# A change to a kernel

A Trainium2 kernel in raw Bass. Each change is traced through the code before it is run; then its result is given, and at the end why.

## The inputs

The reference program's inputs, by name, type and shape:

~~~text
x: float32 [16, 256, 512]
ctx_2048: float32 [16, 256, 512]
L0_xattn_ssm_kernel: float32 [32, 512]
L0_xattn_D: float32 [32]
L0_ffn_router_w: float32 [512, 8]
L0_ffn_Wa: float32 [8, 512, 128]
L0_ffn_Wb: float32 [8, 128, 512]
~~~

## The kernel

This version passes the check below. Lines that stand in the diff are not repeated here, as marked.

~~~python
from contextlib import ExitStack
import concourse.bass as bass
from concourse import mybir
F32 = mybir.dt.float32
F32R = mybir.dt.float32r
ALU = mybir.AluOpType
ACT = mybir.ActivationFunctionType
AX_X = mybir.AxisListType.X
P = 128
B = 16
HD = 8
H = 32
L = 512
NB = L // P
HALF = 2
BH = B // HALF
CH = HD * BH
REC = 36 * BH
D4 = 3 * CH
D0 = D4 + CH // 2
QREC = REC + 3 * BH
CREC = CH + 3 * BH
NREC = NB * HALF
G = 4
NG = H // G
T = G * P
E = 8
# ... lines 28 to 49 stand in the diff
        def sem(name):
            return ctx.enter_context(nc.semaphore(name))
        def bank(name):
# ... lines 53 to 121 stand in the diff
        s_e, s_eu = sem("expert_done"), sem("expert_used")
# ... lines 123 to 134 stand in the diff
                if not before(g, s, G):
                    sp.wait_ge(s_x2, head(g, s - G) + 1)
# ... lines 137 to 169 stand in the diff
                    if convs and not (last and s + 2 >= G):
# ... lines 171 to 180 stand in the diff
        @block.gpsimd
        def _(pool):
            def power(out, base, done):
                nc.gpsimd.tensor_tensor(out, base, minus_half[:, 0:1], ALU.pow).then_inc(done, 1)
            def prep(g, s):
                h = head(g, s)
                pool.wait_ge(s_c[s % 2], 16 * loads(g, s, 2))
                if not before(g, s, 1):
                    pool.wait_ge(s_cd, h)
                c = c_in[:, s % 2]
                nc.gpsimd.tensor_tensor(csum4[:], c[:, :, 0:32], c[:, :, 32:64], ALU.add).then_inc(s_cs, 1)
                pool.wait_ge(s_cs, 3 * h + 1)
                nc.gpsimd.tensor_tensor(csum2[:], csum4[:, :, 0:16], csum4[:, :, 16:32], ALU.add).then_inc(s_cs, 1)
                pool.wait_ge(s_cs, 3 * h + 2)
# ... lines 195 to 201 stand in the diff
                q = qs[:, s % 2]
                for d in (1, 2, 3):
                    nc.gpsimd.tensor_tensor(q[:, :, (d - 1) * CH:d * CH], q[:, :, D0:D0 + CH],
                                            q[:, :, D0 + d * BH:D0 + d * BH + CH], ALU.add).then_inc(s_qs, 1)
                nc.gpsimd.tensor_tensor(q[:, :, D4:D0], q[:, :, D0:D0 + 32], q[:, :, D0 + 32:D0 + 64], ALU.add)\
# ... lines 207 to 213 stand in the diff
                    pool.wait_ge(s_rt, ROUTE * (g - 1) + 1)
                power(rlen[:, i:i + 1], nn2[:, i:i + 1], s_rl)
            nc.gpsimd.memset(minus_half[:], -0.5).then_inc(s_half, 1)
            nc.gpsimd.memset(half[:], 0.5).then_inc(s_half, 1)
            nc.gpsimd.memset(comb_t[:].bitcast(F32), 0.0).then_inc(s_sel, 1)
# ... lines 219 to 229 stand in the diff
            run(pool, group)
        @block.scalar
        def _(act):
            def q_out(g, s):
                h = head(g, s)
                act.wait_ge(s_qT, h + 1)
                if not before(g, s, 2):
                    act.wait_ge(s_wt, NB * (h - 1))
# ... lines 238 to 277 stand in the diff
        def _(pe):
            def transpose_blocks(out, block_of, done):
                for n in range(NB):
                    turned = pe.matmul(out[:, n * P:(n + 1) * P], block_of(n), ident, start=(n == 0),
                                       stop=(n == NB - 1), is_transpose=True, skip_group_check=True)
                turned.then_inc(done, 1)
            def turn_q(g, s):
                h = head(g, s)
                pe.wait_ge(s_qn, h + 1)
                if not before(g, s, 2):
                    pe.wait_ge(s_x2, h - 1)
                transpose_blocks(t_ps, lambda n: qn[:, n * P:(n + 1) * P], s_qT)
# ... lines 290 to 421 stand in the diff
                if r == 0:
                    dve.wait_ge(s_qs, NB * (h + 1))
                    if not before(g, s, 1):
                        dve.wait_ge(s_sum, SUMS * h)
                for f in range(HALF):
                    n = r * HALF + f
                    weighted = nc.vector.tensor_tensor(w[:, n, :], y_ps[r % 2][f][:, 0:REC], qs[:, s % 2, n, 0:REC], ALU.mult)
                weighted.then_inc(s_wt, 1)
            def sum_pairs(g, s):
                h = head(g, s)
                a = w[:, :, D0:REC]
                a2 = a.rearrange("p n (t c) -> p n t c", t=2)
                first = SUMS * h
                def add(out, in0, in1, after):
                    if after:
                        dve.wait_ge(s_sum, first + after)
# ... lines 438 to 453 stand in the diff
                h, i = head(g, s), s % G
                dve.wait_ge(s_att, h + 1)
                if not before(g, s, G):
# ... lines 457 to 482 stand in the diff
                def step(ins):
                    done[0] += 1
                    ins.then_inc(s_rt, 1)
                    dve.wait_ge(s_rt, first + done[0])
                dve.wait_ge(s_rt, first + 1)
                step(nc.vector.tensor_reduce(red[:, 0], lg[:, 0], AX_X, ALU.max))
                step(nc.vector.tensor_tensor(lg[:, 1], lg[:, 0], wide(red[:, 0]), ALU.subtract))
                step(nc.vector.scalar_tensor_tensor(lg[:, 2], lg[:, 1], 0.0, lower, ALU.is_ge, ALU.mult))
                step(nc.vector.tensor_reduce(red[:, 1], lg[:, 2], AX_X, ALU.max))
                step(nc.vector.tensor_tensor(lg[:, 3], lg[:, 2], wide(red[:, 1]), ALU.is_equal))
                step(nc.vector.scalar_tensor_tensor(lg[:, 4], lg[:, 3], -HUGE, lg[:, 1], ALU.mult, ALU.add))
                step(nc.vector.tensor_reduce(red[:, 2], lg[:, 4], AX_X, ALU.max))
                step(nc.vector.tensor_tensor(lg[:, 5], lg[:, 4], wide(red[:, 2]), ALU.is_equal))
                step(nc.vector.tensor_tensor(lg[:, 2], lg[:, 5], lower, ALU.mult))
# ... lines 497 to 554 stand in the diff
    import concourse.bacc as bacc
    from concourse.bass_utils import run_bass_kernel_spmd
    x_t = np.asarray(x).reshape(HALF, BH, H, HD, L).transpose(2, 0, 3, 1, 4).reshape(H, P, L)
    c = np.asarray(ctx_2048).reshape(HALF, BH, H, HD, NB, P)[..., ::-1].transpose(2, 5, 4, 0, 3, 1)
    c_t = np.concatenate([c, c[:, :, :, :, 0:3]], axis=4).reshape(H, P, NREC * CREC)
    consts = np.concatenate([np.eye(P, dtype=np.float32),
                             np.tile(np.arange(E, 0, -1, dtype=np.float32), (P, 1))], axis=1)
    select = np.zeros((40, E, P), np.float32)
    for e in range(E):
        select[e, e] = select[32 + e, e] = 1.0
    ins = {"x_t": x_t, "c_t": c_t, "taps": np.asarray(L0_xattn_ssm_kernel), "skip": np.asarray(L0_xattn_D).reshape(H, 1),
           "w_r": np.asarray(L0_ffn_router_w), "w_a": np.asarray(L0_ffn_Wa), "w_b": np.asarray(L0_ffn_Wb),
           "consts": consts, "select": select}
    nc = bacc.Bacc("TRN2", target_bir_lowering=False, num_devices=1)
    arrays, args = {}, []
    for name, a in ins.items():
        a = np.ascontiguousarray(a)
        arrays[f"in_{name}_dram"] = a
        args.append(nc.dram_tensor(f"in_{name}_dram", a.shape, mybir.dt.from_np(a.dtype), kind="ExternalInput").ap())
    args.append(nc.dram_tensor("out_dram", [H, P, L], F32, kind="ExternalOutput").ap())
    build(nc, *args)
    r = run_bass_kernel_spmd(nc, [arrays], core_ids=[0])
    got = np.asarray(r.results[0]["out_dram"]).reshape(H, HALF, HD, BH, L)
    return np.ascontiguousarray(got.transpose(1, 3, 0, 2, 4).reshape(B, H * HD, L))
~~~

## The check

Each version is built for the chip and then run in the instruction-level simulator with its race detector on. The run must end, and the outputs must be finite and agree with the reference within bounds. A version can fail by a data race, a semaphore race, a deadlock, NaN or inf, wrong values, a read of memory that it has not written, or a refusal by the build. The simulator fills memory that was never written with NaN and refuses most reads of bytes that still belong to an earlier tile.

## Change 1, to the kernel above

~~~diff
--- before.py
+++ after.py
@@ -28,22 +28,30 @@
 RANK = 128
 EPS = 1e-5
 HUGE = 3.0e38
-USES = E + G
 PAD = P + L
-STEPS = [[], [("T", 0)], [("T", 1)], [("T", 2)],
-         [("T", 3), ("L", 0)], [("R", 0)], [("S", 0)], [("S", 1), ("S", 2)],
-         [("S", 3)], [("S", 4)], [("S", 5)], [("S", 6), ("S", 7)],
-         [("O", 0)], [("O", 1)], [("O", 2)], [("O", 3)]]
+PARTS = [(0, 0), (0, 1), (1, 0)]
+TH = T // 2
+USES = 2 * (E + 2)
+STEPS = [[], [("T", 0), ("K", 0)], [("T", 1), ("K", 1)], [("T", 2)],
+         [("T", 3), ("L", 0)], [], [("R", 0)], [("S", 0), ("S", 1), ("S", 2)],
+         [("S", 3), ("S", 4), ("S", 5)], [("S", 6), ("S", 7), ("K", 2)], [("O", (0, 0)), ("K", 3)], [("O", (0, 1))],
+         [("O", (1, 0)), ("O", (1, 1))], [("S", 8), ("S", 9), ("S", 10)], [("S", 11), ("S", 12)],
+         [("S", 13), ("S", 14), ("S", 15)]]
+SPILL = [[("O", (2, 0))], [("O", (2, 1))], [("O", (3, 0))], [], [], [("O", (3, 1))]] + 10 * [[]]
 def head(g, s):
     return g * G + s
 def loads(g, s, ring):
     return g * (G // ring) + s // ring + 1
 def before(g, s, n):
     return isinstance(g, int) and head(g, s) < n
+def use_hidden(n):
+    return n // E * (E + 2) + n % E
+def use_output(i):
+    return i // 2 * (E + 2) + E + i % 2
 SUMS = 10
 ROUTE = 17
 def build(nc, x_t, c_t, taps, skip, w_r, w_a, w_b, consts, select, out_t):
-    padded = nc.dram_tensor("padded_taps", [H, PAD], F32, kind="Internal").ap()
+    padded = [nc.dram_tensor(f"padded_taps_{part}", [H, PAD], F32, kind="Internal").ap() for part in ("high", "low")]
     with ExitStack() as ctx:
         def sb(name, shape, dt=F32):
             return ctx.enter_context(nc.sbuf_tensor(name, shape, dt))
@@ -53,69 +61,75 @@
             return ctx.enter_context(nc.psum_tensor(name, [P, 512], F32))
         cst = sb("cst", [P, P + E])
         ident, preference = cst[:, 0:P], cst[:, P:P + E]
-        sel_f = sb("sel_f", [40, E, P])
         sel = sb("sel", [40, E, P], F32R)
         minus_half = sb("minus_half", [P, G])
-        wa = sb("wa", [P, NB, E, RANK])
+        wa = [sb(f"wa{k}", [P, NB, E, RANK], F32R) for k in range(2)]
         wb = sb("wb", [P, E, L])
-        wr = sb("wr", [P, NB, E])
-        kp = sb("kp", [H, PAD])
+        wr_f = sb("wr_f", [P, NB, E])
+        wr = [sb(f"wr{k}", [P, NB, E], F32R) for k in range(2)]
         skips = sb("skips", [H, 1])
         x_in = sb("x_in", [P, G, L])
         c_in = sb("c_in", [P, 2, NREC, CREC])
-        toep = sb("toep", [P, 2, L])
+        toep = [sb(f"toep{k}", [P, 2, L], F32R) for k in range(2)]
         csum4 = sb("csum4", [P, NREC, CH // 2])
         csum2 = sb("csum2", [P, NREC, CH // 4])
         half = sb("half", [P, NREC, BH])
         csum1 = sb("csum1", [P, NREC, BH])
         csum = sb("csum", [P, NREC, BH])
         cdiff = sb("cdiff", [P, NREC, CH])
-        pair = sb("pair", [P, 2, NREC, REC])
+        prod = sb("prod", [P, NREC, REC])
+        pair = [sb(f"pair{k}", [P, 2, NREC, REC], F32R) for k in range(2)]
+        kpp = [pair[k][0:H, 1].rearrange("p n c -> p (n c)")[:, 0:PAD] for k in range(2)]
         qn = sb("qn", [P, L])
         qs = sb("qs", [P, 2, NREC, QREC])
         w = sb("w", [P, NREC, REC])
-        u = sb("u", [P, NREC, CH])
         att = sb("att", [P, NREC, CH])
-        stat1 = sb("stat1", [P, 6])
-        mom1, mean1, dev1 = sb("mom1", [P, 2, 5]), sb("mean1", [P, 2]), sb("dev1", [P, 2])
+        kp = w[0:H].rearrange("p n c -> p (n c)")[:, 0:PAD]
+        junk = sb("junk", [P, L])
+        total1, nmean1, dev1 = sb("total1", [P, 2]), sb("nmean1", [P, 2]), sb("dev1", [P, 2])
         ve1 = sb("ve1", [P, 2])
         rstd1 = sb("rstd1", [P, 2])
         x2 = sb("x2", [P, G, L])
-        stat2 = sb("stat2", [P, 6])
-        mom2, mean2, dev2 = sb("mom2", [P, G, 5]), sb("mean2", [P, G]), sb("dev2", [P, G])
+        total2, nmean2, dev2 = sb("total2", [P, G]), sb("nmean2", [P, G]), sb("dev2", [P, G])
         ve2 = sb("ve2", [P, G])
         rstd2 = sb("rstd2", [P, G])
         nn = sb("nn", [P, G])
         nn2 = sb("nn2", [P, G])
         rlen = sb("rlen", [P, G])
         xn = sb("xn", [P, 2, L])
-        xn_t = sb("xn_t", [P, NB, T])
+        xn_t = [sb(f"xn_t{k}", [P, NB, T], F32R) for k in range(2)]
         res = sb("res", [P, G, L])
         lg = sb("lg", [P, 6, G, E])
         red = sb("red", [P, 6, G])
         ex = sb("ex", [P, G, E])
         comb = sb("comb", [P, G, E])
         comb_t = sb("comb_t", [40, T], F32R)
-        cw = sb("cw", [P, 2, T])
-        hs = sb("hs", [P, E, T])
+        cw = sb("cw", [P, 2, TH])
+        hs = sb("hs", [P, E, TH])
+        wa_f = hs[:].rearrange("p e t -> p (e t)")
+        sel_f = res[0:40].rearrange("p i l -> p (i l)")[:, 0:E * P]
         y_ps = [[bank(f"y{i}{f}") for f in range(HALF)] for i in range(2)]
         t_ps = bank("t_ps")
         m_ps = bank("m_ps")
         e_ps = [bank("e0"), bank("e1")]
         s_const, s_w, s_taps = sem("const_loaded"), sem("weights_loaded"), sem("taps_loaded")
-        s_pad0, s_padd, s_padw = sem("pad_zeroed"), sem("skip_added"), sem("padded_written")
+        s_pad0, s_padd, s_padw = sem("pad_zeroed"), sem("padded_steps"), sem("padded_written")
+        s_stage, s_wah, s_wal = sem("weights_staged"), sem("weights_high"), sem("weights_low")
+        s_wb = sem("output_weights_loaded")
         s_x = [sem(f"x_loaded{i}") for i in range(G)]
         s_c = [sem(f"c_loaded{i}") for i in range(2)]
         s_t = [sem(f"toep_loaded{i}") for i in range(2)]
         s_sel, s_selr, s_half = sem("comb_rows_zeroed"), sem("select_rounded"), sem("minus_half_ready")
-        s_bn, s_mo1, s_ve1, s_rstd1 = sem("stats1"), sem("meanvar1"), sem("var_eps1"), sem("rstd1_ready")
+        s_mo1, s_dev1, s_ve1, s_rstd1 = sem("mean_steps1"), sem("deviations1"), sem("var_eps1"), sem("rstd1_ready")
         s_cs, s_csum, s_cd, s_pair = sem("channel_sum_steps"), sem("channel_sum"), sem("channel_diff"), sem("pairs_ready")
+        s_prod, s_ph = sem("products"), sem("pairs_high")
         s_qn, s_qT, s_qev, s_qs = sem("q_normed"), sem("q_transposed"), sem("q_evacuated"), sem("q_sums")
         s_y, s_wt = sem("conv_done"), sem("weighted")
         s_sum, s_att = sem("sum_steps"), sem("att_transposed")
-        s_x2, s_bn2, s_mo2, s_ve2 = sem("x2_ready"), sem("stats2"), sem("meanvar2"), sem("var_eps2")
+        s_x2, s_mo2, s_dev2, s_ve2 = sem("x2_ready"), sem("mean_steps2"), sem("deviations2"), sem("var_eps2")
         s_rs2, s_nn0, s_nn, s_rl = sem("rstd2_ready"), sem("length_part"), sem("squared_length"), sem("rlength_ready")
-        s_res, s_xn, s_xT, s_xev = sem("residual_kept"), sem("xn_ready"), sem("xn_transposed"), sem("xn_evacuated")
+        s_res, s_xn, s_xT, s_xev = sem("residual_kept"), sem("xn_ready"), sem("xn_transposed"), sem("xn_high")
+        s_xlo = sem("xn_low")
         s_lg, s_rt, s_ex = sem("logits"), sem("routing_steps"), sem("exp_done")
         s_cT, s_cH, s_cL = sem("combine_transposed"), sem("combine_high"), sem("combine_low")
         s_cb, s_cc = sem("combine_spread"), sem("combine_copied")
@@ -123,12 +137,13 @@
         s_out = [sem(f"stored{i}") for i in range(G)]
         block = ctx.enter_context(nc.Block())
         def run(eng, group):
-            group(0, convs=True, experts=False, last=False)
-            group(1, convs=True, experts=True, last=False)
+            group(0, convs=True, experts=False, spill=False, last=False)
+            group(1, convs=True, experts=True, spill=False, last=False)
             with eng.Fori(2, NG - 1) as g:
-                group(g, convs=True, experts=True, last=False)
-            group(NG - 1, convs=True, experts=True, last=True)
-            group(NG, convs=False, experts=True, last=True)
+                group(g, convs=True, experts=True, spill=True, last=False)
+            group(NG - 1, convs=True, experts=True, spill=True, last=True)
+            group(NG, convs=False, experts=True, spill=True, last=True)
+            group(NG + 1, convs=False, experts=False, spill=True, last=True)
         @block.sync
         def _(sp):
             def load_x(g, s):
@@ -137,33 +152,40 @@
                 sp.dma_start(x_in[:, s % G, :], x_t[head(g, s)]).then_inc(s_x[s % G], 16)
             def load_c(g, s):
                 if not before(g, s, 2):
-                    sp.wait_ge(s_pair, 2 * (head(g, s) - 1))
+                    sp.wait_ge(s_prod, 2 * (head(g, s) - 1))
                 sp.dma_start(c_in[:, s % 2], c_t[head(g, s)].rearrange("p (n c) -> p n c", n=NREC))\
                     .then_inc(s_c[s % 2], 16)
             def load_toeplitz(g, s):
                 if not before(g, s, 2):
                     sp.wait_ge(s_y, NB * (head(g, s) - 1))
-                sp.dma_start(toep[:, s % 2, :], bass.AP(padded.tensor, head(g, s) * PAD + 1, [[1, P], [1, L]]))\
-                    .then_inc(s_t[s % 2], 16)
+                for k in range(2):
+                    sp.dma_start(toep[k][:, s % 2, :].bitcast(F32), bass.AP(padded[k].tensor, head(g, s) * PAD + 1, [[1, P], [1, L]]))\
+                        .then_inc(s_t[s % 2], 16)
             load_x(0, 0)
             sp.dma_start(cst[:], consts).then_inc(s_const, 16)
             load_c(0, 0)
-            sp.wait_ge(s_pad0, 1)
             sp.dma_start(kp[:, P:PAD], taps).then_inc(s_taps, 16)
             sp.dma_start(skips[:], skip).then_inc(s_taps, 16)
             load_x(0, 1)
             load_c(0, 1)
-            sp.wait_ge(s_padd, 1)
-            sp.dma_start(padded, kp[:]).then_inc(s_padw, 16)
+            sp.wait_ge(s_padd, 3)
+            for k in range(2):
+                sp.dma_start(padded[k], kpp[k].bitcast(F32)).then_inc(s_padw, 16)
             load_x(0, 2)
-            sp.wait_ge(s_padw, 16)
+            sp.dma_start(sel_f, select).then_inc(s_w, 16)
+            sp.dma_start(wr_f[:], w_r.rearrange("(c p) e -> p c e", p=P)).then_inc(s_w, 16)
+            sp.wait_ge(s_padw, 32)
             load_toeplitz(0, 0)
-            sp.dma_start(sel_f[:], select).then_inc(s_w, 16)
-            for n in range(NB):
-                sp.dma_start(wa[:, n], w_a[:, n * P:(n + 1) * P, :].rearrange("e p n -> p e n")).then_inc(s_w, 16)
-            sp.dma_start(wb[:], w_b.rearrange("e p n -> p e n")).then_inc(s_w, 16)
-            sp.dma_start(wr[:], w_r.rearrange("(c p) e -> p c e", p=P)).then_inc(s_w, 16)
-            def group(g, convs, experts, last):
+            def stage(k):
+                if k:
+                    sp.wait_ge(s_wal, k)
+                for n in range(2):
+                    sp.dma_start(wa_f[:, n * E * RANK:(n + 1) * E * RANK].rearrange("p (e n) -> p e n", e=E),
+                                 w_a[:, (2 * k + n) * P:(2 * k + n + 1) * P, :].rearrange("e p n -> p e n"))\
+                        .then_inc(s_stage, 16)
+            stage(0)
+            sp.dma_start(wb[:], w_b.rearrange("e p n -> p e n")).then_inc(s_wb, 16)
+            def group(g, convs, experts, spill, last):
                 for s in range(G):
                     if convs and not (last and s + 1 >= G):
                         load_toeplitz(g, s + 1)
@@ -171,10 +193,17 @@
                         load_c(g, s + 2)
                     if convs and not (last and s + 3 >= G):
                         load_x(g, s + 3)
+                    if before(g, 0, 1) and s == 1:
+                        stage(1)
+                    if spill and s == 2:
+                        store(g - 2, 2)
+                        store(g - 2, 3)
                 if experts:
-                    for i in range(G):
-                        sp.wait_ge(s_eu, USES * (g - 1) + E + i + 1)
-                        sp.dma_start(out_t[head(g - 1, i)], res[:, i, :]).then_inc(s_out[i], 16)
+                    store(g - 1, 0)
+                    store(g - 1, 1)
+            def store(k, i):
+                sp.wait_ge(s_eu, USES * k + use_output(i) + 1)
+                sp.dma_start(out_t[head(k, i)], res[:, i, :]).then_inc(s_out[i], 16)
             run(sp, group)
             for i in range(G):
                 sp.wait_ge(s_out[i], 16 * NG)
@@ -195,7 +224,7 @@
                 nc.gpsimd.tensor_tensor(csum1[:], csum2[:, :, 0:8], csum2[:, :, 8:16], ALU.add).then_inc(s_cs, 1)
                 pool.wait_ge(s_cs, 3 * h + 3)
                 nc.gpsimd.tensor_tensor(csum[:], csum1[:], half[:], ALU.mult).then_inc(s_csum, 1)
-                pool.wait_ge(s_ve1, 2 * h + 2)
+                pool.wait_ge(s_ve1, h + 1)
                 power(rstd1[:, s % 2:s % 2 + 1], ve1[:, s % 2:s % 2 + 1], s_rstd1)
             def q_sums(g, s):
                 pool.wait_ge(s_qev, 2 * head(g, s) + 2)
@@ -207,7 +236,7 @@
                     .then_inc(s_qs, 1)
             def lengths(g, s):
                 h, i = head(g, s), s % G
-                pool.wait_ge(s_ve2, 2 * h + 2)
+                pool.wait_ge(s_ve2, h + 1)
                 power(rstd2[:, i:i + 1], ve2[:, i:i + 1], s_rs2)
                 pool.wait_ge(s_nn, h + 1)
                 if s >= 0 and not before(g, 0, G):
@@ -219,11 +248,11 @@
             pool.wait_ge(s_half, 2)
             prep(0, 0)
             q_sums(0, 0)
-            def group(g, convs, experts, last):
+            def group(g, convs, experts, spill, last):
                 for s in range(G):
                     if convs and not (last and s == G - 1):
                         prep(g, s + 1)
-                    if (convs or s == 0) and not before(g, s, 1):
+                    if (convs or (experts and s == 0)) and not before(g, s, 1):
                         lengths(g, s - 1)
                     if convs and not (last and s == G - 1):
                         q_sums(g, s + 1)
@@ -238,40 +267,89 @@
                 src = t_ps[:].rearrange("p (n c) -> p n c", n=NREC)
                 nc.scalar.copy(qs[:, s % 2, :, D0:D0 + CH], src).then_inc(s_qev, 1)
                 nc.scalar.copy(qs[:, s % 2, :, REC:QREC], src[:, :, 0:3 * BH]).then_inc(s_qev, 1)
-            def keep(g, i):
-                act.wait_ge(s_x2, head(g - 1, i) + 1)
-                if not before(g, 0, 2 * G):
-                    act.wait_ge(s_out[i], 16 * (g - 1))
+            def moments(row, h, k, total, nmean, dev, steps, done):
+                nc.scalar.activation(junk[:], row, ACT.Copy, accum_out=total[:, k:k + 1]).then_inc(steps, 1)
+                act.wait_ge(steps, 2 * h + 1)
+                nc.scalar.mul(nmean[:, k:k + 1], total[:, k:k + 1], -1.0 / L).then_inc(steps, 1)
+                act.wait_ge(steps, 2 * h + 2)
+                nc.scalar.activation(junk[:], row, ACT.Square, bias=nmean[:, k:k + 1], accum_out=dev[:, k:k + 1])\
+                    .then_inc(done, 1)
+            def moments1(g, s):
+                h, k = head(g, s), s % 2
+                act.wait_ge(s_x[s % G], 16 * loads(g, s, G))
+                if not before(g, s, 2):
+                    act.wait_ge(s_qn, h - 1)
+                if not before(g, s, 3):
+                    act.wait_ge(s_dev2, h - 2)
+                elif h:
+                    act.wait_ge(s_dev1, h)
+                moments(x_in[:, s % G, :], h, k, total1, nmean1, dev1, s_mo1, s_dev1)
+            def moments2(g, s):
+                h, i = head(g, s), s % G
+                act.wait_ge(s_x2, h + 1)
+                act.wait_ge(s_dev1, min(h + 3, H) if isinstance(g, int) else h + 3)
+                moments(x2[:, i, :], h, i, total2, nmean2, dev2, s_mo2, s_dev2)
+            def split_pairs(g, s):
+                h, k = head(g, s), s % 2
+                act.wait_ge(s_prod, 2 * (h + 1))
+                if not before(g, s, 2):
+                    act.wait_ge(s_y, NB * (h - 1))
+                elif s == 1:
+                    act.wait_ge(s_padw, 32)
+                nc.scalar.copy(pair[0][:, k], prod[:]).then_inc(s_ph, 1)
+            def keep(k, i):
+                act.wait_ge(s_x2, head(k, i) + 1)
+                if not before(k, 0, G):
+                    act.wait_ge(s_out[i], 16 * k)
                 nc.scalar.copy(res[:, i, :], x2[:, i, :]).then_inc(s_res, 1)
-            def xn_out(g, i):
-                act.wait_ge(s_xT, head(g - 1, i) + 1)
-                nc.scalar.copy(xn_t[:, :, i * P:(i + 1) * P], m_ps[:].rearrange("p (c t) -> p c t", c=NB))\
+            def xn_out(k, i):
+                act.wait_ge(s_xT, head(k, i) + 1)
+                nc.scalar.copy(xn_t[0][:, :, i * P:(i + 1) * P], m_ps[:].rearrange("p (c t) -> p c t", c=NB))\
                     .then_inc(s_xev, 1)
-            def route(g):
-                act.wait_ge(s_rt, ROUTE * (g - 1) + 3)
+            def exponentials(k):
+                act.wait_ge(s_rt, ROUTE * k + 3)
                 nc.scalar.activation(ex[:], lg[:, 1], ACT.Exp).then_inc(s_ex, 1)
-                act.wait_ge(s_cT, g)
-                if before(g, 0, 2 * G):
+            def combine_high(k):
+                act.wait_ge(s_cT, k + 1)
+                if before(k, 0, G):
                     act.wait_ge(s_sel, 1)
                 nc.scalar.copy(comb_t[0:E, :], m_ps[0:E, :]).then_inc(s_cH, 1)
-            def spread(g, e):
-                act.wait_ge(s_cb, E * (g - 1) + e + 1)
-                if e >= 2:
-                    act.wait_ge(s_eu, USES * (g - 1) + e - 1)
-                nc.scalar.copy(cw[:, e % 2, :], m_ps[:]).then_inc(s_cc, 1)
-            def group(g, convs, experts, last):
+            def spread(k, n):
+                act.wait_ge(s_cb, 2 * E * k + n + 1)
+                if n >= 2:
+                    act.wait_ge(s_eu, USES * k + use_hidden(n - 2) + 1)
+                nc.scalar.copy(cw[:, n % 2, :], m_ps[:, 0:TH]).then_inc(s_cc, 1)
+            def group(g, convs, experts, spill, last):
                 for s in range(G):
+                    more = convs and not (last and s == G - 1)
                     for r in range(NB):
-                        if r == 2 and convs and not (last and s == G - 1):
+                        if r == 0 and more:
+                            moments1(g, s + 1)
+                        if r == 1 and (convs or (experts and s == 0)) and not before(g, s, 1):
+                            moments2(g, s - 1)
+                        if r == 2 and more:
+                            split_pairs(g, s + 1)
                             q_out(g, s + 1)
+                        if before(g, 0, 1) and r == 3 and s in (0, 1):
+                            act.wait_ge(s_stage, 32 * (s + 1))
+                            nc.scalar.copy(wa[0][:, 2 * s:2 * s + 2].rearrange("p n e r -> p (n e r)"), wa_f).then_inc(s_wah, 1)
+                        if before(g, 0, 1) and r == 3 and s == 2:
+                            act.wait_ge(s_w, 32)
+                            nc.scalar.copy(sel[:].rearrange("p e m -> p (e m)"), sel_f).then_inc(s_selr, 1)
+                            nc.scalar.copy(wr[0][:], wr_f[:]).then_inc(s_wah, 1)
                         for what, n in STEPS[s * NB + r] if experts else ():
                             if what == "T":
-                                keep(g, n)
-                                xn_out(g, n)
+                                xn_out(g - 1, n)
+                            if what == "K":
+                                keep(g - 1, n)
+                            if what == "L":
+                                exponentials(g - 1)
                             if what == "R":
-                                route(g)
+                                combine_high(g - 1)
                             if what == "S":
-                                spread(g, n)
+                                spread(g - 1, n)
+            moments1(0, 0)
+            split_pairs(0, 0)
             q_out(0, 0)
             run(act, group)
         @block.tensor
@@ -290,132 +368,134 @@
             def convolve(g, s, r):
                 h = head(g, s)
                 if r == 0:
-                    pe.wait_ge(s_t[s % 2], 16 * loads(g, s, 2))
-                    pe.wait_ge(s_pair, 2 * (h + 1))
+                    pe.wait_ge(s_t[s % 2], 32 * loads(g, s, 2))
+                    pe.wait_ge(s_pair, h + 1)
                 if not (before(g, s, 1) and r < 2):
                     pe.wait_ge(s_wt, NB * h + r - 1)
                 for f in range(HALF):
                     for n in range(r + 1):
-                        product = pe.matmul(y_ps[r % 2][f][:, 0:REC], toep[:, s % 2, (r - n) * P:(r - n + 1) * P],
-                                            pair[:, s % 2, n * HALF + f, :], start=(n == 0), stop=(n == r))
+                        for a, b in PARTS:
+                            product = pe.matmul(y_ps[r % 2][f][:, 0:REC], toep[a][:, s % 2, (r - n) * P:(r - n + 1) * P],
+                                                pair[b][:, s % 2, n * HALF + f, :], start=(n == 0 and (a, b) == PARTS[0]),
+                                                stop=(n == r and (a, b) == PARTS[-1]))
                 product.then_inc(s_y, 1)
             def turn_attention(g, s):
                 h = head(g, s)
                 pe.wait_ge(s_sum, SUMS * (h + 1))
                 pe.wait_ge(s_qev, 2 * min(h + 2, H) if isinstance(g, int) else 2 * (h + 2))
                 transpose_blocks(t_ps, lambda n: att[:, n * HALF:(n + 1) * HALF, :], s_att)
-            def turn_x(g, i):
-                pe.wait_ge(s_xn, head(g - 1, i) + 1)
+            def turn_x(k, i):
+                pe.wait_ge(s_xn, head(k, i) + 1)
                 if i > 0:
-                    pe.wait_ge(s_xev, head(g - 1, i))
-                elif not before(g, 0, 2 * G):
-                    pe.wait_ge(s_cc, E * (g - 1))
+                    pe.wait_ge(s_xlo, head(k, i))
+                elif not before(k, 0, G):
+                    pe.wait_ge(s_cc, 2 * E * k)
                 transpose_blocks(m_ps, lambda n: xn[:, i % 2, n * P:(n + 1) * P], s_xT)
-            def logits(g):
-                pe.wait_ge(s_xev, G * g)
-                if before(g, 0, 2 * G):
-                    pe.wait_ge(s_w, 16 * (NB + 3))
+            def logits(k):
+                pe.wait_ge(s_xlo, G * (k + 1))
+                if before(k, 0, G):
+                    pe.wait_ge(s_wal, 3)
                 for i in range(G):
                     for n in range(NB):
-                        product = pe.matmul(m_ps[:, i * E:(i + 1) * E], xn_t[:, n, i * P:(i + 1) * P], wr[:, n, :],
-                                            start=(i == 0 and n == 0), stop=(n == NB - 1), skip_group_check=True)
+                        for a, b in PARTS:
+                            product = pe.matmul(m_ps[:, i * E:(i + 1) * E], xn_t[a][:, n, i * P:(i + 1) * P], wr[b][:, n, :],
+                                                start=(i == 0 and n == 0 and (a, b) == PARTS[0]),
+                                                stop=(n == NB - 1 and (a, b) == PARTS[-1]), skip_group_check=True)
                 product.then_inc(s_lg, 1)
-            def turn_combine(g):
-                pe.wait_ge(s_rt, ROUTE * g)
+            def turn_combine(k):
+                pe.wait_ge(s_rt, ROUTE * (k + 1))
                 for i in range(G):
                     turned = pe.matmul(m_ps[0:E, i * P:(i + 1) * P], comb[:, i, :], ident, start=(i == 0),
                                        stop=(i == G - 1), is_transpose=True, skip_group_check=True)
                 turned.then_inc(s_cT, 1)
-            def expert_bank(g, n):
-                if n >= 2 or not before(g, 0, 2 * G):
-                    pe.wait_ge(s_eu, USES * (g - 1) + n - 1)
-            def hidden(g, e):
-                if e == 0:
-                    pe.wait_ge(s_cL, g)
-                    if before(g, 0, 2 * G):
+            def expert_bank(k, use):
+                if use >= 2 or not before(k, 0, G):
+                    pe.wait_ge(s_eu, USES * k + use - 1)
+            def hidden(k, n):
+                half, e = n // E, n % E
+                rows = slice(half * TH, (half + 1) * TH)
+                if n == 0:
+                    pe.wait_ge(s_cL, k + 1)
+                    if before(k, 0, G):
                         pe.wait_ge(s_selr, 1)
                 else:
-                    pe.wait_ge(s_cc, E * (g - 1) + e)
-                pe.matmul(m_ps[:], sel[:, e, :], comb_t[:], start=True, stop=True).then_inc(s_cb, 1)
-                expert_bank(g, e)
-                for n in range(NB):
-                    product = pe.matmul(e_ps[e % 2][:], wa[:, n, e, :], xn_t[:, n, :], start=(n == 0), stop=(n == NB - 1))
+                    pe.wait_ge(s_cc, 2 * E * k + n)
+                pe.matmul(m_ps[:, 0:TH], sel[:, e, :], comb_t[:, rows], start=True, stop=True).then_inc(s_cb, 1)
+                expert_bank(k, use_hidden(n))
+                for c in range(NB):
+                    for a, b in PARTS:
+                        product = pe.matmul(e_ps[n % 2][:, 0:TH], wa[a][:, c, e, :], xn_t[b][:, c, rows],
+                                            start=(c == 0 and (a, b) == PARTS[0]), stop=(c == NB - 1 and (a, b) == PARTS[-1]))
                 product.then_inc(s_e, 1)
-            def outputs(g, i):
-                expert_bank(g, E + i)
-                if i == 0:
-                    pe.wait_ge(s_eu, USES * (g - 1) + E)
-                for e in range(E):
-                    product = pe.matmul(e_ps[i % 2][:], hs[:, e, i * P:(i + 1) * P], wb[:, e, :],
+            def outputs(k, i, part):
+                if part == 0:
+                    expert_bank(k, use_output(i))
+                    if i % 2 == 0:
+                        pe.wait_ge(s_eu, USES * k + use_output(i))
+                    if before(k, 0, G) and i == 0:
+                        pe.wait_ge(s_wb, 16)
+                for e in range(part * E // 2, (part + 1) * E // 2):
+                    product = pe.matmul(e_ps[i % 2][:], hs[:, e, i % 2 * P:(i % 2 + 1) * P], wb[:, e, :],
                                         start=(e == 0), stop=(e == E - 1))
-                product.then_inc(s_e, 1)
-            def group(g, convs, experts, last):
+                if part == 1:
+                    product.then_inc(s_e, 1)
+            def group(g, convs, experts, spill, last):
                 for s in range(G):
                     for r in range(NB):
                         if convs:
                             convolve(g, s, r)
-                        if r == 0 and (convs or s == 0) and not before(g, s, 1):
+                        if r == 0 and (convs or (experts and s == 0)) and not before(g, s, 1):
                             turn_attention(g, s - 1)
                         if r == 2 and convs and not (last and s == G - 1):
                             turn_q(g, s + 1)
+                        for what, n in SPILL[s * NB + r] if spill else ():
+                            outputs(g - 2, *n)
                         for what, n in STEPS[s * NB + r] if experts else ():
                             if what == "T":
-                                turn_x(g, n)
+                                turn_x(g - 1, n)
                             if what == "L":
-                                logits(g)
+                                logits(g - 1)
                             if what == "R":
-                                turn_combine(g)
+                                turn_combine(g - 1)
                             if what == "S":
-                                hidden(g, n)
+                                hidden(g - 1, n)
                             if what == "O":
-                                outputs(g, n)
+                                outputs(g - 1, *n)
             pe.wait_ge(s_const, 16)
             turn_q(0, 0)
             run(pe, group)
         @block.vector
         def _(dve):
-            def variance(row, k, h, to, s_stats, s_steps, s_done):
-                stat, mom, mean, dev, ve = to
-                m = mom[:, k]
-                nc.vector.bn_stats(stat[:], row).then_inc(s_stats, 1)
-                dve.wait_ge(s_stats, h + 1)
-                nc.vector.tensor_tensor(m[:, 0:3], stat[:, 0:3], stat[:, 3:6], ALU.add).then_inc(s_steps, 1)
-                nc.vector.tensor_tensor(m[:, 3:4], stat[:, 1:2], stat[:, 4:5], ALU.subtract).then_inc(s_steps, 1)
-                dve.wait_ge(s_steps, 3 * h + 2)
-                nc.vector.tensor_scalar(mean[:, k:k + 1], m[:, 1:2], 0.5, None, ALU.mult)
-                nc.vector.scalar_tensor_tensor(m[:, 4:5], m[:, 3:4], L / 4, m[:, 3:4], ALU.mult, ALU.mult).then_inc(s_steps, 1)
-                dve.wait_ge(s_steps, 3 * h + 3)
-                nc.vector.tensor_tensor(dev[:, k:k + 1], m[:, 4:5], m[:, 2:3], ALU.add).then_inc(s_done, 1)
-                dve.wait_ge(s_done, 2 * h + 1)
-                nc.vector.tensor_scalar(ve[:, k:k + 1], dev[:, k:k + 1], 1.0 / L, EPS, ALU.mult, ALU.add).then_inc(s_done, 1)
-            def moments(g, s):
-                h, k = head(g, s), s % 2
-                dve.wait_ge(s_x[s % G], 16 * loads(g, s, G))
-                variance(x_in[:, s % G, :], k, h, (stat1, mom1, mean1, dev1, ve1), s_bn, s_mo1, s_ve1)
+            def var_eps(h, k, dev, ve, s_dev, s_ve):
+                dve.wait_ge(s_dev, h + 1)
+                nc.vector.tensor_scalar(ve[:, k:k + 1], dev[:, k:k + 1], 1.0 / L, EPS, ALU.mult, ALU.add).then_inc(s_ve, 1)
             def norm_q(g, s):
                 h, k = head(g, s), s % 2
                 dve.wait_ge(s_rstd1, h + 1)
                 if not before(g, s, 1):
                     dve.wait_ge(s_qT, h)
-                nc.vector.tensor_scalar(qn[:], x_in[:, s % G, :], mean1[:, k:k + 1], rstd1[:, k:k + 1],
-                                        ALU.subtract, ALU.mult).then_inc(s_qn, 1)
-            def pairs(g, s):
-                h, k = head(g, s), s % 2
-                c = c_in[:, k]
+                nc.vector.tensor_scalar(qn[:], x_in[:, s % G, :], nmean1[:, k:k + 1], rstd1[:, k:k + 1],
+                                        ALU.add, ALU.mult).then_inc(s_qn, 1)
+            def products(g, s):
+                h = head(g, s)
+                c = c_in[:, s % 2]
                 dve.wait_ge(s_csum, h + 1)
                 if not before(g, s, 1):
-                    dve.wait_ge(s_pair, 2 * h)
+                    dve.wait_ge(s_pair, h)
                 nc.vector.tensor_tensor(
                     cdiff[:].rearrange("p n (k b) -> p n k b", b=BH), c[:, :, 0:CH].rearrange("p n (k b) -> p n k b", b=BH),
                     csum[:].unsqueeze(2).to_broadcast([P, NREC, HD, BH]), ALU.subtract).then_inc(s_cd, 1)
-                if not before(g, s, 2):
-                    dve.wait_ge(s_y, NB * (h - 1))
                 for d in (1, 2, 3):
-                    nc.vector.tensor_tensor(pair[:, k, :, (d - 1) * CH:d * CH], c[:, :, 0:CH],
+                    nc.vector.tensor_tensor(prod[:, :, (d - 1) * CH:d * CH], c[:, :, 0:CH],
                                             c[:, :, d * BH:d * BH + CH], ALU.mult)
-                nc.vector.tensor_tensor(pair[:, k, :, D4:D0], c[:, :, 0:32], c[:, :, 32:64], ALU.mult).then_inc(s_pair, 1)
+                nc.vector.tensor_tensor(prod[:, :, D4:D0], c[:, :, 0:32], c[:, :, 32:64], ALU.mult).then_inc(s_prod, 1)
                 dve.wait_ge(s_cd, h + 1)
-                nc.vector.scalar_tensor_tensor(pair[:, k, :, D0:REC], cdiff[:], 2.0, c[:, :, 0:CH], ALU.mult, ALU.mult).then_inc(s_pair, 1)
+                nc.vector.scalar_tensor_tensor(prod[:, :, D0:REC], cdiff[:], 2.0, c[:, :, 0:CH], ALU.mult, ALU.mult)\
+                    .then_inc(s_prod, 1)
+            def split_pairs(g, s):
+                h, k = head(g, s), s % 2
+                dve.wait_ge(s_ph, h + 1)
+                nc.vector.tensor_tensor(pair[1][:, k], prod[:], pair[0][:, k].bitcast(F32), ALU.subtract).then_inc(s_pair, 1)
             def weigh(g, s, r):
                 h = head(g, s)
                 dve.wait_ge(s_y, NB * h + r + 1)
@@ -438,16 +518,14 @@
                     nc.vector.tensor_tensor(out, in0, in1, ALU.add).then_inc(s_sum, 1)
                 dve.wait_ge(s_wt, NB * (h + 1))
                 add(a, a, w[:, :, 0:CH], 0)
-                add(u[:], w[:, :, CH:2 * CH], w[:, :, 2 * CH:D4], 0)
+                if not before(g, s, 1):
+                    dve.wait_ge(s_att, h)
+                add(att[:], w[:, :, CH:2 * CH], w[:, :, 2 * CH:D4], 0)
                 add(a2, a2, w[:, :, D4:D0].unsqueeze(2).to_broadcast([P, NREC, 2, CH // 2]), 1)
-                add(a, a, u[:], 3)
+                add(a, a, att[:], 3)
                 for d in (1, 2, 3):
                     k, lo, after = d * BH, (d - 1) * CH, 2 * d + 2
-                    out = a
-                    if d == 3:
-                        out = att[:]
-                        if not before(g, s, 1):
-                            dve.wait_ge(s_att, h)
+                    out = att[:] if d == 3 else a
                     add(out[:, :, k:CH], a[:, :, k:CH], w[:, :, lo:lo + CH - k], after)
                     add(out[:, :, 0:k], a[:, :, 0:k], w[:, :, lo + CH - k:lo + CH], after)
             def residual(g, s):
@@ -457,26 +535,33 @@
                     dve.wait_ge(s_res, h - G + 1)
                 nc.vector.tensor_tensor(x2[:, i, :], t_ps[:], x_in[:, i, :], ALU.add).then_inc(s_x2, 1)
                 dve.wait_ge(s_x2, h + 1)
-                variance(x2[:, i, :], i, h, (stat2, mom2, mean2, dev2, ve2), s_bn2, s_mo2, s_ve2)
+            def lengths(g, s):
+                h, i = head(g, s), s % G
+                var_eps(h, i, dev2, ve2, s_dev2, s_ve2)
                 dve.wait_ge(s_rs2, h + 1)
                 nc.vector.scalar_tensor_tensor(nn[:, i:i + 1], rstd2[:, i:i + 1], rstd2[:, i:i + 1], dev2[:, i:i + 1],
                                                ALU.mult, ALU.mult).then_inc(s_nn0, 1)
                 dve.wait_ge(s_nn0, h + 1)
                 nc.vector.tensor_scalar(nn2[:, i:i + 1], nn[:, i:i + 1], 1e-24, None, ALU.max).then_inc(s_nn, 1)
-            def norm_x(g, i):
-                n = head(g - 1, i)
+            def norm_x(k, i):
+                n = head(k, i)
                 dve.wait_ge(s_rs2, n + 1)
-                if i >= 2 or not before(g, 0, 2 * G):
+                if i >= 2 or not before(k, 0, G):
                     dve.wait_ge(s_xT, n - 1)
-                nc.vector.tensor_scalar(xn[:, i % 2, :], x2[:, i, :], mean2[:, i:i + 1], rstd2[:, i:i + 1],
-                                        ALU.subtract, ALU.mult).then_inc(s_xn, 1)
-            def scale_logits(g):
-                dve.wait_ge(s_lg, g)
-                dve.wait_ge(s_rl, G * g)
+                nc.vector.tensor_scalar(xn[:, i % 2, :], x2[:, i, :], nmean2[:, i:i + 1], rstd2[:, i:i + 1],
+                                        ALU.add, ALU.mult).then_inc(s_xn, 1)
+            def xn_low(k, i):
+                dve.wait_ge(s_xev, head(k, i) + 1)
+                high = xn_t[0][:, :, i * P:(i + 1) * P].bitcast(F32)
+                nc.vector.tensor_tensor(xn_t[1][:, :, i * P:(i + 1) * P], m_ps[:].rearrange("p (c t) -> p c t", c=NB),
+                                        high, ALU.subtract).then_inc(s_xlo, 1)
+            def scale_logits(k):
+                dve.wait_ge(s_lg, k + 1)
+                dve.wait_ge(s_rl, G * (k + 1))
                 nc.vector.tensor_tensor(lg[:, 0], m_ps[:, 0:G * E].rearrange("p (i e) -> p i e", i=G),
                                         rlen[:].unsqueeze(2).to_broadcast([P, G, E]), ALU.mult).then_inc(s_rt, 1)
-            def route(g):
-                first = ROUTE * (g - 1)
+            def route(k):
+                first = ROUTE * k
                 done = [1]
                 wide = lambda a: a.unsqueeze(2).to_broadcast([P, G, E])
                 lower = preference.unsqueeze(1).to_broadcast([P, G, E])
@@ -497,58 +582,79 @@
                 step(nc.vector.tensor_reduce(red[:, 3], lg[:, 2], AX_X, ALU.max))
                 step(nc.vector.tensor_tensor(lg[:, 4], lg[:, 2], wide(red[:, 3]), ALU.is_equal))
                 step(nc.vector.tensor_tensor(lg[:, 0], lg[:, 3], lg[:, 4], ALU.add))
-                dve.wait_ge(s_ex, g)
+                dve.wait_ge(s_ex, k + 1)
                 step(nc.vector.tensor_tensor(lg[:, 5], ex[:], lg[:, 0], ALU.mult))
                 step(nc.vector.reduce_sum(red[:, 4], lg[:, 5], AX_X))
                 step(nc.vector.reciprocal(red[:, 5], red[:, 4]))
                 step(nc.vector.tensor_tensor(comb[:], lg[:, 5], wide(red[:, 5]), ALU.mult))
-                dve.wait_ge(s_cH, g)
+            def combine_low(k):
+                dve.wait_ge(s_cH, k + 1)
                 nc.vector.tensor_tensor(comb_t[32:32 + E, :], m_ps[0:E, :], comb_t[0:E, :].bitcast(F32), ALU.subtract)\
                     .then_inc(s_cL, 1)
-            def weigh_hidden(g, e):
-                dve.wait_ge(s_e, USES * (g - 1) + e + 1)
-                dve.wait_ge(s_cc, E * (g - 1) + e + 1)
-                nc.vector.tensor_tensor(hs[:, e, :], e_ps[e % 2][:], cw[:, e % 2, :], ALU.mult).then_inc(s_eu, 1)
-            def finish(g, i):
-                dve.wait_ge(s_e, USES * (g - 1) + E + i + 1)
-                dve.wait_ge(s_res, head(g - 1, i) + 1)
+            def weigh_hidden(k, n):
+                dve.wait_ge(s_e, USES * k + use_hidden(n) + 1)
+                dve.wait_ge(s_cc, 2 * E * k + n + 1)
+                nc.vector.tensor_tensor(hs[:, n % E, :], e_ps[n % 2][:, 0:TH], cw[:, n % 2, :], ALU.mult).then_inc(s_eu, 1)
+            def finish(k, i):
+                dve.wait_ge(s_e, USES * k + use_output(i) + 1)
+                dve.wait_ge(s_res, head(k, i) + 1)
                 nc.vector.tensor_tensor(res[:, i, :], e_ps[i % 2][:], res[:, i, :], ALU.add).then_inc(s_eu, 1)
-            nc.vector.memset(kp[:, 0:P], 0.0).then_inc(s_pad0, 1)
-            moments(0, 0)
+            nc.vector.memset(kp[:, 0:P], 0.0)
             dve.wait_ge(s_taps, 32)
             nc.vector.tensor_tensor(kp[:, P:P + 1], kp[:, P:P + 1], skips[:], ALU.add).then_inc(s_padd, 1)
+            dve.wait_ge(s_padd, 1)
+            nc.vector.tensor_copy(kpp[0], kp).then_inc(s_padd, 1)
+            dve.wait_ge(s_padd, 2)
+            nc.vector.tensor_tensor(kpp[1], kp, kpp[0].bitcast(F32), ALU.subtract).then_inc(s_padd, 1)
+            var_eps(0, 0, dev1, ve1, s_dev1, s_ve1)
             norm_q(0, 0)
-            pairs(0, 0)
-            def group(g, convs, experts, last):
+            products(0, 0)
+            split_pairs(0, 0)
+            def group(g, convs, experts, spill, last):
                 for s in range(G):
                     more = convs and not (last and s == G - 1)
                     for r in range(NB):
+                        if r == 3 and more:
+                            split_pairs(g, s + 1)
                         if convs:
                             weigh(g, s, r)
-                        if r == 0 and more:
-                            moments(g, s + 1)
-                        if r == 1 and (convs or s == 0) and not before(g, s, 1):
+                        if r == 1 and more:
+                            var_eps(head(g, s + 1), (s + 1) % 2, dev1, ve1, s_dev1, s_ve1)
+                        if r == 1 and (convs or (experts and s == 0)) and not before(g, s, 1):
                             residual(g, s - 1)
                         if r == 1 and more:
                             norm_q(g, s + 1)
                         if r == 2 and more:
-                            pairs(g, s + 1)
+                            products(g, s + 1)
+                        if r == 2 and (convs or (experts and s == 0)) and not before(g, s, 1):
+                            lengths(g, s - 1)
                         if r == NB - 1 and convs:
                             sum_pairs(g, s)
                         if experts and s == 0:
-                            norm_x(g, r)
-                        if before(g, 0, 1) and s == 1 and r == 0:
-                            dve.wait_ge(s_w, 16 * (NB + 3))
-                            nc.vector.tensor_copy(sel[:], sel_f[:]).then_inc(s_selr, 1)
+                            norm_x(g - 1, r)
+                        if before(g, 0, 1) and r == 3 and s in (1, 2):
+                            dve.wait_ge(s_wah, s)
+                            nc.vector.tensor_tensor(wa[1][:, 2 * s - 2:2 * s].rearrange("p n e r -> p (n e r)"), wa_f,
+                                                    wa[0][:, 2 * s - 2:2 * s].rearrange("p n e r -> p (n e r)").bitcast(F32),
+                                                    ALU.subtract).then_inc(s_wal, 1)
+                        if before(g, 0, 1) and r == 3 and s == 3:
+                            dve.wait_ge(s_wah, 3)
+                            nc.vector.tensor_tensor(wr[1][:], wr_f[:], wr[0][:].bitcast(F32), ALU.subtract).then_inc(s_wal, 1)
+                        for what, n in SPILL[s * NB + r] if spill else ():
+                            if n[1]:
+                                finish(g - 2, n[0])
                         for what, n in STEPS[s * NB + r] if experts else ():
+                            if what == "T":
+                                xn_low(g - 1, n)
                             if what == "L":
-                                scale_logits(g)
+                                scale_logits(g - 1)
+                                route(g - 1)
                             if what == "R":
-                                route(g)
+                                combine_low(g - 1)
                             if what == "S":
-                                weigh_hidden(g, n)
-                            if what == "O":
-                                finish(g, n)
+                                weigh_hidden(g - 1, n)
+                            if what == "O" and n[1]:
+                                finish(g - 1, n[0])
             run(dve, group)
 def kernel(x, ctx_2048, L0_xattn_ssm_kernel, L0_xattn_D, L0_ffn_router_w, L0_ffn_Wa, L0_ffn_Wb):
     import numpy as np
~~~

### Trace

1. Hunks in order.
- Constants: PARTS, TH=256, USES=20, new STEPS and SPILL, and `use_hidden`/`use_output`. `padded` becomes two DRAM tensors.
- Buffers: F32R pairs `wa`, `wr`, `toep`, `pair`, `xn_t`. New `prod`, `junk`, totals. `u` and the bn buffers go. `kp` aliases `w`, `kpp` aliases `pair[k][0:H, 1]`, `wa_f` aliases `hs`, `sel_f` aliases `res`.
- Semaphores: stage, wah, wal, wb, dev, prod, ph, xlo are added. s_pad0 is no longer used.
- SP: double Toeplitz loads, staged weights, stores moved. Pool: s_ve waits count one per head.
- ACT: moments, pair and weight rounding. PE: three-part products, half-token experts, split outputs. DVE: low halves, `att` as scratch, new order.

2. Does SBUF still fit? In fp32 words per partition:
- cst 136, sel 1024, minus_half 4, wa 8192, wb 4096, wr_f and wr 96, skips 1, x_in 2048, c_in 1408, toep 2048: 19053.
- csum4 to cdiff 1088, prod 2304, pair 9216, qn 512, qs 4992, w 2304, att 512, junk 512: running total 40493.
- First statistics 10, x2 2048, second ones 32, xn 1024, xn_t 4096, res 2048, lg to comb 280, comb_t 512, cw 512, hs 2048: total 53103.

That is 212412 bytes against 212992 (208 KiB, which the Trainium skill's SBUF page gives as approximately usable). Rounding the small tensors up to 32 bytes adds 292, giving 212704. It fits narrowly; a coarser rounding would not, and that stays a residual risk.

3. Startup aliases. DVE zeroes `kp[:, 0:P]` while DMA fills `kp[:, P:PAD]`: disjoint columns. DVE waits s_taps 32, adds, waits 1, copies to `kpp[0]`, waits 2, subtracts into `kpp[1]`. SP waits s_padd 3 and stores both. Could head 1's pairs overwrite slot 1 too early? ACT `split_pairs(0,1)` takes `elif s == 1: act.wait_ge(s_padw, 32)`, and DVE's low part waits s_ph 2, behind it. `w` is rewritten only after s_y, which depends on the Toeplitz load after s_padw 32.

4. Weight staging. `wa_f` has 8*256=2048 words and each stage writes two runs of 1024. ACT waits 32 at s=0, DVE subtracts at s=1 (s_wah 1), SP waits s_wal 1 and reloads, ACT at s=1,r=3 waits 64. Is that a cycle? DVE at s=1,r=3 needs only ACT's s=1,r=2 `split_pairs`, already issued, so no. SP's earlier `load_x(0,4)` waits s_x2 1, met at s=1,r=1. `wr` gives s_wal 3, and `logits` waits 3. `sel_f` is 1024 words of `res`, read by ACT in group 0 before ACT itself writes `res` in group 1.

5. Statistics. `junk` is shared by both moment kinds. `moments1` of head 5 waits s_dev2 3, set by `moments2` of head 2 one iteration before. `moments2` of head 3 then waits s_dev1 6, given by head 5. At the end h=30 waits min(33,32)=32, and head 31 in group 8 waits 32. Inside one call the waits 2h+1 and 2h+2 order sum, mean and square. `nmean1` reuse is closed by s_qn h-1; `nmean2` reuse by s_x2, as residual follows `norm_x` on DVE.

6. Pairs. `products` waits s_pair h, so `prod` was read by both splitters. ACT waits s_prod 2(h+1) and s_y 4(h-1); PE waits s_pair h+1. `load_c` waits s_prod, which stands behind csum. All readers of each ring slot are covered. Toeplitz increments total 32 per load and PE waits 32*loads; the next load of a slot waits on s_y.

7. `att` as scratch. Adds 1 and 2 write a and att, and the att write now follows `dve.wait_ge(s_att, h)`. Add 3 waits 1, add 4 waits 3 and so sees att. The d=3 adds (9 and 10) rewrite att after wait 8. Ten increments match SUMS.

8. m_ps. `turn_x` 1 waits s_xlo; DVE's `xn_low` waits s_xev, so the ACT and DVE reads do not overlap. `logits` waits s_xlo 4(k+1). `turn_combine` follows all 17 route increments: 1 scale, 12 steps, 4 more. `combine_low` waits s_cH, `hidden` 0 waits s_cL, and later ones wait s_cc. The next group's `turn_x` 0 waits 16k copies. One start flag covers the logits bank; other columns find cleared bits, the idiom of the Trainium skill's PSUM page.

9. Expert uses. Hidden 0..7 are uses 0..7, outputs 0,1 are 8,9, hidden 8..15 are 10..17, outputs 2,3 are 18,19. Bank parity agrees with the use number throughout. Bank wait use-1 means use-2 has been consumed. Does hidden 8 overwrite hs under outputs 0,1? DVE waits s_e 20k+11, and the TensorE page says matmuls complete in program order, so those outputs have finished. Output 2 waits s_eu 20k+18. Its two halves lie at steps 0 and 1 of the next group, output 3 at 2 and 5, and hidden 0 comes at 7, so no open accumulation is cut.

10. Stores and `res`. `keep(g-1,2)` at step 9 waits for `store(g-2,2)`. SP reaches it after `load_x(g,5)`, which waits for residual(g,1) on DVE at step 9; that needs K1 from step 2 and not K2, so no cycle. K0 and K1 wait for stores issued at the end of group g-1 after its step 12. Residual(g,2) at step 13 needs K2; residual(g+1,-1) at step 1 needs K3. Group 9 stores the last outputs 2 and 3, so each s_out reaches 16*8.

11. Loop order. ACT at step 4 computes exponentials while DVE in `route` waits s_ex; ACT needs s_rt 17k+3, issued before that wait. Pool's rlen wait is met at step 4, before lengths at step 6. Last group: pool, ACT, PE and DVE all use the same `experts and s == 0` condition.

12. Values and legality. High and low parts keep three of the four products; the dropped one is low times low. wb and hs stay fp32. F32R operands come from rounding ACT or DVE writes, apart from the zeros that Pool's memset leaves in `comb_t`, and toep from DMA of already rounded bytes seen as F32. One PSUM tensor per DVE input set holds, and Pool touches no PSUM. How the builder checks F32R written by a bitcast DMA is not in the printed lines.

13. No fault was found. The riskiest new access is `weigh_hidden` reusing hs between token halves, closed by `dve.wait_ge(s_e, USES * k + use_hidden(n) + 1)`. Narrow SBUF space and F32R rules leave some doubt. The forecast is a pass.

Verdict before the run: it passes the check (chance of passing: 79 in 100).

### Result

The version passed the check.

## Why change 1 passed

A near version deadlocked:

~~~text
DeadlockException: Deadlock detected!
simulate(): machine quiescent with 7 timeline(s) still parked — deadlock:
  The program has branches, so an instruction said to be still to come may never run.
  Core 0: PL is stuck at I-764 (TensorTensor, kernel.py:213): var_eps2 (Sem142) is 32 and must be >= 36. Everything found on this core that adds to it has run; DVE I-5967 (TensorScalarPtr, kernel.py:471) is the last in program order.
  Core 0: DVE is stuck at I-6096 (EventSemaphore, just after kernel.py:601): barrier_Pool_Activation_PE_DVE_SP_release (Sem97) is 0 and must be >= 1. PL I-6101 (EventSemaphore) would add 4, but comes 5 instructions after I-764, where PL is stuck.
[cut]
~~~

From that version to this one:

~~~diff
--- before.py
+++ after.py
@@ -253,5 +253,5 @@
                     if convs and not (last and s == G - 1):
                         prep(g, s + 1)
-                    if (convs or s == 0) and not before(g, s, 1):
+                    if (convs or (experts and s == 0)) and not before(g, s, 1):
                         lengths(g, s - 1)
                     if convs and not (last and s == G - 1):
~~~

The trip count is the easy place to break. `run` gains `group(NG + 1, convs=False, experts=False, spill=True, last=True)`, a tenth group only for the late outputs. With `NG` = 8 and `G` = 4 that is g = 9. Pool's guard `if (convs or (experts and s == 0)) and not before(g, s, 1):` is false there. In group 8 it is true at s = 0, so head 31 still gets its lengths.

The near version differs only in that guard, which read `(convs or s == 0)`. In group 9 Pool then calls `lengths(9, -1)`: head 35, and `pool.wait_ge(s_ve2, h + 1)` asks for 36. `var_eps` adds one per head and there are 32 heads, hence the message's "var_eps2 (Sem142) is 32 and must be >= 36", with the last producer already run. ACT's `moments2`, PE's `turn_attention` and DVE's `residual` and `lengths` all stand behind the whole guard `(convs or (experts and s == 0))`, so nothing supplies heads 32 to 35. DVE is parked only on the closing barrier, behind Pool.

The rule comes from code and message: a wait must not ask for more increments than its producers ever make.

On a chip. No chip run of this version is shown, and a pass in the simulator leaves that open.

The trace in hindsight. The forecast was right. Step 11 decided it: "pool, ACT, PE and DVE all use the same `experts and s == 0` condition". It gave no numbers; for group 9 they are head 35 and a wait for 36 against 32 increments. Step 13 ranked the reuse of `hs` as riskiest instead, and its closing wait is sound. Recounted and correct are the 53103 words, 17 routing increments, 10 sums, uses 0 to 19 and the 16*8 store count. The pass settles, for build and simulator, two open doubts: the narrow SBUF total of step 2, and step 12's F32R tiles filled by a bitcast DMA. Step 12 left that builder check open and did not guess.

To carry over. When a software pipeline gains a drain group, evaluate every engine's guard at that group's index and flags, and compare each wait with the total its semaphore can ever reach.
